# A change to a kernel

A Trainium2 kernel in raw Bass for eight cores. Each change is traced through the code before it is run; then its result is given, and at the end why.

## The inputs

From the reference program:

~~~python
kernel_name = 'mk_sandwich_d1_jaxref_4096_1839da'
def setup_inputs(seed: int = 0):
    np.random.seed(seed)
    _w = jnp.asarray
    def _L0_attn_setup():
        import math
        import jax, jax.numpy as jnp
        import numpy as np
        NUM_HEADS = 32
        HIDDEN = 4096
        HEAD_DIM = HIDDEN // NUM_HEADS
        NEG_INF = -1e+30
        def _alibi_slopes(n: int) -> jnp.ndarray:
            cp2 = 2 ** math.floor(math.log2(n))
            base = 2.0 ** (-2.0 ** (-(math.log2(cp2) - 3)))
            slopes = base ** np.arange(1, cp2 + 1, dtype=np.float64)
            if cp2 != n:
                extra_base = 2.0 ** (-2.0 ** (-(math.log2(2 * cp2) - 3)))
                rem = min(cp2, n - cp2)
                extra = extra_base ** np.arange(1, 1 + 2 * rem, 2, dtype=np.float64)
                slopes = np.concatenate([slopes, extra])
            return jnp.asarray(slopes, dtype=jnp.float32)
        key = jax.random.key(seed)
        k1, k2, k3 = jax.random.split(key, 3)
        B, S = (2, 2048)
        hidden_states = jax.random.normal(k1, (B, S, HIDDEN), dtype=jnp.float32)
        Wqkv = jax.random.normal(k2, (HIDDEN, NUM_HEADS * HEAD_DIM + 2 * HEAD_DIM), dtype=jnp.float32) * 0.02
        Wo = jax.random.normal(k3, (HIDDEN, HIDDEN), dtype=jnp.float32) * 0.02
        return {'hidden_states': hidden_states, 'Wqkv': Wqkv, 'Wo': Wo}
    _L0_attn_in = _L0_attn_setup()
    def _L0_ffn_setup():
        import jax, jax.numpy as jnp
        import numpy as np
        import math
        D = 4096
        TOKENS = (4, 2048)
        P = 0.8
        def conn_dense(kernel, x):
            w = jnp.where(kernel, jnp.asarray(1.0, x.dtype), jnp.asarray(-1.0, x.dtype))
            return x @ w
        def ei_dense(x, kernel, scale, p):
            in_dim = x.shape[-1]
            ne = round(in_dim * p)
            x_exc = x[..., :ne]
            x_inh = x[..., ne:]
            xx = jnp.concatenate([x_exc, -p / (1.0 - p) * x_inh], axis=-1)
            return scale * conn_dense(kernel, xx)
        key = jax.random.key(seed)
        ks = jax.random.split(key, 4)
        x = jax.random.normal(ks[0], (*TOKENS, D), dtype=jnp.float32)
        k0 = jax.random.bernoulli(ks[1], 0.5, (D, D))
        k1 = jax.random.bernoulli(ks[2], 0.5, (D, D))
        k2 = jax.random.bernoulli(ks[3], 0.5, (D, D))
        s = jnp.asarray(1.0 / math.sqrt(D), dtype=jnp.float32)
        return {'x': x, 'k0': k0, 's0': s, 'k1': k1, 's1': s, 'k2': k2, 's2': s}
    _L0_ffn_in = _L0_ffn_setup()
    _d = {
        "L0_attn_hidden_states": _L0_attn_in["hidden_states"],
        "L0_attn_Wqkv": _L0_attn_in["Wqkv"],
        "L0_attn_Wo": _L0_attn_in["Wo"],
        "L0_ffn_k0": _L0_ffn_in["k0"],
        "L0_ffn_s0": _L0_ffn_in["s0"],
        "L0_ffn_k1": _L0_ffn_in["k1"],
        "L0_ffn_s1": _L0_ffn_in["s1"],
        "L0_ffn_k2": _L0_ffn_in["k2"],
        "L0_ffn_s2": _L0_ffn_in["s2"],
    }
    _x0 = _d["L0_attn_hidden_states"]
    _d["L0_attn_hidden_states"] = jax.random.normal(jax.random.fold_in(jax.random.key(seed), 1), (8, 2048, 4096), dtype=_x0.dtype)
    del _x0
    return _d
~~~

## The kernel

This version passes the check below. Parts that the changes do not touch are left out, as marked.

~~~python
import math
import contextlib
import numpy as np
import ml_dtypes
import concourse.bass as bass
import concourse.mybir as mybir
from concourse.bass_utils import run_bass_kernel_spmd
F32 = mybir.dt.float32
BF16 = mybir.dt.bfloat16
U8 = mybir.dt.uint8
AF = mybir.ActivationFunctionType
ALU = mybir.AluOpType
D = 4096
S = 2048
NH = 32
HD = 128
NE = 3277
TB = 512
NB = 4
EPS = 1e-5
SCALE = float(np.float32(HD ** -0.5))
NEG = -1e30
# ... lines 23 to 29 stand in the diff
    return [float(np.float32(base ** (h + 1))) for h in range(NH)]
SLOPES = _slopes()
def _tier(h):
    if h < 4:
        return 64
    if h < 8:
        return 128
    if h < 12:
        return 256
    return 512
def _subtiles(h, qq, kt):
    qs = max(0, kt * 128 - qq * 512)
    T = _tier(h)
    qg0 = qq * 512 + qs
    qg_end = (qq + 1) * 512
    subs = []
    q = qg0
    while q < qg_end:
        q_hi = min(qg_end, (q // T + 1) * T)
        subs.append((q - qg0, q_hi - q, kt * 128 - (q_hi - 1)))
        q = q_hi
    return qs, 512 - qs, subs
def _plan_ebias():
    cols = {}
    for h in range(NH):
        for qq in range(4):
            for kt in range(4 * qq + 4):
                for _, _, delta in _subtiles(h, qq, kt)[2]:
                    cols.setdefault((h, delta), len(cols))
    tab = np.zeros((128, max(1, len(cols))), dtype=np.float32)
    p = np.arange(128, dtype=np.float64)
    for (h, delta), c in cols.items():
        tab[:, c] = (SLOPES[h] * (p + delta)).astype(np.float32)
    return cols, tab
EB_COLS, EB_TAB = _plan_ebias()
ORDER = [("qkv", 0), ("wo", 0),
         ("qkv", 1), ("f1", 0), ("f2", 0), ("f3", 0), ("wo", 1),
         ("qkv", 2), ("f1", 1), ("f2", 1), ("f3", 1), ("wo", 2),
         ("qkv", 3), ("f1", 2), ("f2", 2), ("wo", 3), ("f3", 2),
         ("f1", 3), ("f2", 3), ("f3", 3)]
LN_AT = {("wo", 0): [(0, 1)], ("qkv", 1): [(1, 0)], ("wo", 1): [(0, 2)],
         ("qkv", 2): [(1, 1)], ("wo", 2): [(0, 3)], ("qkv", 3): [(1, 2)],
         ("f3", 2): [(1, 3)]}
LN2_AT = {("wo", 1): 0, ("wo", 2): 1, ("f1", 3): 2}
ATT_AT = {("f1", 0): 1, ("f1", 1): 2, ("f1", 2): 3}
QKV_ORDER = [32, 33] + list(range(32))
NTILES = {"qkv": 34, "wo": 32, "f1": 32, "f2": 32, "f3": 32}
BASE, AFFB, EVAB, EVDB = {}, {}, {}, {}
_n = _a = _ea = _ed = 0
for _st in ORDER:
    BASE[_st], AFFB[_st], EVAB[_st], EVDB[_st] = _n, _a, _ea, _ed
    _n += NTILES[_st[0]]
    _a += 32 if _st[0] in ("f1", "f2", "f3") else 0
    _ea += NTILES[_st[0]] if _st[0] in ("qkv", "wo", "f3") else 0
    _ed += 32 if _st[0] in ("f1", "f2") else 0
NT_ALL = _n
LNI = {(0, 0): 0}
for _st in ORDER:
    for _l in LN_AT.get(_st, []):
        LNI[_l] = len(LNI)
XUSE = [(0, 0, tl) for tl in range(4)]
for _st in ORDER:
    if _st in LN2_AT:
        XUSE += [(2, LN2_AT[_st], tl) for tl in range(4)]
    for _k, _i in LN_AT.get(_st, []):
        XUSE += [(_k, _i, tl) for tl in range(4)]
XUSE += [(2, 3, tl) for tl in range(4)]
XI = {use: n for n, use in enumerate(XUSE)}
N1 = {use: n for n, use in enumerate([x for x in XUSE if x[0] == 1])}
N2 = {use: n for n, use in enumerate([x for x in XUSE if x[0] == 2])}
RQ = {}
for _tl in range(4):
    RQ["x", 0, 0, _tl] = len(RQ)
for _st in ORDER:
    if _st[0] == "qkv" and _st[1] > 0:
        RQ["y", _st[1] - 1] = len(RQ)
    if _st == ("f3", 2):
        RQ["y", 3] = len(RQ)
    if _st in LN2_AT:
        RQ["f", LN2_AT[_st]] = len(RQ)
    for _k, _i in LN_AT.get(_st, []):
        for _tl in range(4):
            RQ["x", _k, _i, _tl] = len(RQ)
RQ["f", 3] = len(RQ)
# ... lines 114 to 129 stand in the diff
    ATT_BASE[_i] = _j
    _j += len(att_steps(_i))
def diag_count(i):
    return sum(NH * 4 for _ in range(i))
def t_slots(stage):
    if stage in LN2_AT:
        return [15 + 5 * tl for tl in range(4)], [13 + 5 * tl for tl in range(4)]
    return [6 + 6 * tl for tl in range(4)], [4 + 6 * tl for tl in range(4)]
def build_program():
    nc = bass.Bass("TRN2", target_bir_lowering=False)
    x_h = nc.dram_tensor("x", [S, D], F32, kind="ExternalInput").ap()
    wq_h = nc.dram_tensor("wq", [34, 128, D], F32, kind="ExternalInput").ap()
    wo_h = nc.dram_tensor("wo", [32, 128, D], F32, kind="ExternalInput").ap()
    k_h = [nc.dram_tensor(f"k{n}", [32, 128, D], U8, kind="ExternalInput").ap()
# ... lines 144 to 150 stand in the diff
    eb_h = nc.dram_tensor("ebias", [128, EB_TAB.shape[1]], F32,
                          kind="ExternalInput").ap()
    x1_h = nc.dram_tensor("x1sp", [S, D], F32, kind="Internal").ap()
    out_h = nc.dram_tensor("out", [S, D], F32, kind="ExternalOutput").ap()
    ctx = contextlib.ExitStack()
    def sbt(name, shape, dt):
        return ctx.enter_context(nc.sbuf_tensor(name, shape, dt))
    Xb = sbt("Xb", [128, 32 * TB], BF16)
    Qb = sbt("Qb", [128, 32 * TB], BF16)
# ... lines 160 to 174 stand in the diff
    sv1 = sbt("sv1", [1, 4], F32)
    svec = sbt("svec", [128, 12], F32)
    cst = sbt("cst", [128, 2], F32)
    bnx = sbt("bnx", [128, 8, 6], F32)
    mvx = sbt("mvx", [128, 2, 2], F32)
    lnx = sbt("lnx", [128, 4], F32)
    rsx = sbt("rsx", [128, 2], F32)
    bny = sbt("bny", [128, 4, 8, 6], F32)
    mvy = sbt("mvy", [128, 4, 2], F32)
    rsy = sbt("rsy", [128, 4], F32)
    c1 = sbt("c1", [128, 4, 4], F32)
    bnf = sbt("bnf", [128, 4, 8, 6], F32)
    mvf = sbt("mvf", [128, 4, 2], F32)
    rsf = sbt("rsf", [128, 4], F32)
    cc = sbt("cc", [128, 4], F32)
    cm = sbt("cm", [128, 4], F32)
# ... lines 191 to 197 stand in the diff
    sIni = sem("sIni")
    sW = [sem(f"sW{n}") for n in range(NS)]
    sAff = sem("sAff")
    sTile = sem("sTile")
    sEvA = sem("sEvA")
    sEvD = sem("sEvD")
    sST = sem("sST")
# ... lines 205 to 210 stand in the diff
    sZN = sem("sZN")
    sTr = sem("sTr")
    sTev = sem("sTev")
    sXL = [sem("sXL0"), sem("sXL1")]
    sX1 = sem("sX1")
    sX1S = [sem("sX1S0"), sem("sX1S1")]
    sO2 = sem("sO2")
    sOUT = [sem("sOUT0"), sem("sOUT1")]
    def fm(buf, c):
        return buf[:, c * TB:(c + 1) * TB]
    def tm(buf, tl, lo, hi):
        return buf[:, tl * D + lo:tl * D + hi]
    def t_dst(buf, r, tl):
        return buf[:, :].rearrange("p (c n) -> p c n", n=TB)[
            :, r * 8:r * 8 + 8, tl * 128:(tl + 1) * 128]
    LN_DST = {0: Xb, 1: Vx}
    def ln_dst(kind, i):
        return Qb if (kind, i) == (1, 3) else LN_DST[kind]
    class Once:
        def __init__(self, e):
            self.e = e
            self.seen = {}
        def wait_ge(self, s, v):
            if v > self.seen.get(id(s), 0):
                self.seen[id(s)] = v
                self.e.wait_ge(s, v)
    with ctx:
# ... lines 238 to 256 stand in the diff
                v.tensor_scalar(svec[:, 4:6], svec[:, 0:2], 2.0, None, ALU.mult)
                v.tensor_scalar(svec[:, 6:7], svec[:, 2:3], 1.0, None, ALU.mult)
                v.tensor_scalar(svec[:, 7:9], svec[:, 0:2], 2.0 * EI, None, ALU.mult)
        with nc.Block() as blk:
            @blk.gpsimd
            def _(gp):
                for stage in ORDER:
                    kind, i = stage
                    for p in range(NTILES[kind]):
                        n = BASE[stage] + p
                        if kind == "qkv":
                            src = wq_h[QKV_ORDER[p]]
                        elif kind == "wo":
                            src = wo_h[p]
                        else:
                            src = k_h[("f1", "f2", "f3").index(kind)][p]
                        if n >= NS:
                            gp.wait_ge(sTile, n - NS + 1)
                        gp.dma_start(out=wst[:, n % NS, :], in_=src
# ... lines 276 to 279 left out
            def _(sy):
                for u, use in enumerate(XUSE):
                    kind, i, tl = use
                    row = i * TB + tl * 128
                    src = x1_h if kind == 2 else x_h
                    for hf in range(2):
# ... lines 286 to 293 left out
                        sy.dma_start(out=xf[:, hf * 2048:(hf + 1) * 2048],
                                     in_=src[row:row + 128,
# ... lines 296 to 308 left out
                                         in_=xf[:, hf * 2048:(hf + 1) * 2048]
                                         ).then_inc(sOUT[hf], 16)
            @blk.tensor
            def _(t):
                tw = Once(t)
                free = {}
                def bank(b):
                    if b in free:
                        tw.wait_ge(*free[b])
                    return pb[b]
                def weight(stage, p):
                    n = BASE[stage] + p
                    if stage[0] in ("f1", "f2", "f3"):
                        tw.wait_ge(sAff, AFFB[stage] + p + 1)
# ... lines 323 to 349 stand in the diff
                    h, kt = steps[j]
                    qs, wd, _ = _subtiles(h, i, kt)
                    g = ATT_BASE[i] + j
                    tw.wait_ge(sEvA, EVAB["qkv", i] + 2 + h + 1)
                    bank(S0 + g % 2)
                    t.matmul(pb[S0 + g % 2][:, 0:wd],
                             KT[:, kt * 128:(kt + 1) * 128],
                             Qb[:, h * TB + qs:(h + 1) * TB],
                             start=True, stop=True).then_inc(sST, 1)
                    free[S0 + g % 2] = (sEXP, g + 1)
                def transposes(kind, i, tl):
                    L = 4 * LNI[kind, i] + tl
                    tw.wait_ge(sZN, L + 1)
                    for r in range(4):
                        b = T0 + r % 2
                        bank(b)
                        for c in range(8):
                            m = t.transpose(pt[b][:, c, :],
                                            zn[:, (r * 8 + c) * 128:
                                               (r * 8 + c + 1) * 128], idt[:])
                        m.then_inc(sTr, 1)
                        free[b] = (sTev, 4 * L + r + 1)
                def beside(stage, p):
                    for kind, i in LN_AT.get(stage, []):
                        for tl, slot in enumerate(t_slots(stage)[0]):
                            if slot == p:
                                transposes(kind, i, tl)
                def feature_major(stage, src, due, ai, off, fo):
                    kind, i = stage
                    for p in range(NTILES[kind]):
                        w = weight(stage, p)
                        b = (BASE[stage] + p) % 2
                        bank(b)
                        if fo == 33 and p == 1:
                            for tl in range(4):
                                for c in range(32):
                                    m = t.matmul(
                                        pb[b][:, tl * 128:(tl + 1) * 128],
                                        src[:, c * TB + tl * 128:
                                            c * TB + tl * 128 + 128],
                                        w[:, c * 128:(c + 1) * 128],
                                        start=(c == 0), stop=(c == 31))
                        else:
                            for c in range(32):
                                if kind == "f2" and p == 0 and c >= 29:
                                    tw.wait_ge(sEvD, EVDB["f1", i] + c + 1)
                                m = t.matmul(pb[b][:, :],
                                             w[:, c * 128:(c + 1) * 128],
# ... lines 398 to 407 stand in the diff
                        else:
                            free[b] = (sEvD, EVDB[stage] + p + 1)
                        beside(stage, p)
                def token_major(stage, src):
                    kind, i = stage
                    for s in range(8):
                        for g in range(4):
                            p = 4 * s + g
# ... lines 416 to 422 stand in the diff
                                b = (4 * s + tl) % 6
                                if g == 0:
                                    bank(b)
                                for ii in range(8):
                                    c = g * 8 + ii
                                    m = t.matmul(
                                        pb[b][:, :],
                                        src[:, c * TB + tl * 128:
                                            c * TB + tl * 128 + 128],
                                        w[:, ii * 512:(ii + 1) * 512],
                                        start=(c == 0), stop=(c == 31))
# ... lines 434 to 461 stand in the diff
                        token_major(stage, Vx)
            @blk.vector
            def _(v):
                vw = Once(v)
                done = {"aff": 0}
                def affine_to(kidx):
                    while done["aff"] < kidx:
                        a = done["aff"]
                        st = [x for x in ORDER if x[0] in ("f1", "f2", "f3")
                              and AFFB[x] <= a < AFFB[x] + 32][0]
                        n = BASE[st] + a - AFFB[st]
                        vw.wait_ge(sW[n % NS], 16 * (n // NS + 1))
                        v.tensor_scalar(wst[:, n % NS, :], wst[:, n % NS, :],
                                        2.0, -1.0, ALU.mult, ALU.add
# ... lines 476 to 486 left out
                def normalise(use):
                    kind, i, tl = use
                    L = 4 * LNI[kind, i] + tl
                    vw.wait_ge(sRs, RQ["x", kind, i, tl] + 1)
                    if L > 0:
                        vw.wait_ge(sTr, 4 * L)
                    v.tensor_scalar(zn[:, :], xf[:, :], mvx[:, L % 2, 0:1],
                                    rsx[:, L % 2:L % 2 + 1],
                                    ALU.subtract, ALU.mult).then_inc(sZN, 1)
                def ln0(i):
                    for tl in range(4):
                        use = (0, i, tl)
                        vw.wait_ge(sXL[0], 16 * (XI[use] + 1))
                        vw.wait_ge(sXL[1], 16 * (XI[use] + 1))
# ... lines 501 to 504 left out
                def ln1(i):
                    vw.wait_ge(sRs, RQ["y", i] + 1)
                    v.scalar_tensor_tensor(c1[:, i, :], mvy[:, :, 0], -1.0,
                                           rsy[:, :], ALU.mult, ALU.mult)
                    for tl in range(4):
                        use = (1, i, tl)
                        for hf in range(2):
                            vw.wait_ge(sXL[hf], 16 * (XI[use] + 1))
                            lo, hi = hf * 2048, (hf + 1) * 2048
                            v.scalar_tensor_tensor(
                                xf[:, lo:hi], tm(Ub, tl, lo, hi),
                                rsy[:, tl:tl + 1], xf[:, lo:hi],
                                ALU.mult, ALU.add).then_inc(sX1, 1)
# ... lines 518 to 523 left out
                def ln2(i):
                    vw.wait_ge(sRs, RQ["f", i] + 1)
                    v.scalar_tensor_tensor(cm[:, :], mvf[:, :, 0], -1.0,
                                           rsf[:, :], ALU.mult, ALU.mult)
# ... lines 528 to 530 left out
                    for tl in range(4):
                        for hf in range(2):
                            vw.wait_ge(sXL[hf], 16 * (XI[2, i, tl] + 1))
                            lo, hi = hf * 2048, (hf + 1) * 2048
                            v.scalar_tensor_tensor(
                                xf[:, lo:hi], tm(Xb, tl, lo, hi),
                                rsf[:, tl:tl + 1], xf[:, lo:hi],
                                ALU.mult, ALU.add)
                            v.drain()
                            v.tensor_scalar(xf[:, lo:hi], xf[:, lo:hi],
                                            cc[:, tl:tl + 1], None, ALU.add
                                            ).then_inc(sO2, 1)
                            yield
                def att_mask(i, j):
                    steps = att_steps(i)
                    if j < len(steps):
                        h, kt = steps[j]
                        g = ATT_BASE[i] + j
                        if kt >= 4 * i:
                            vw.wait_ge(sST, g + 1)
                            v.tensor_tensor(pb[S0 + g % 2][:, 0:128],
                                            pb[S0 + g % 2][:, 0:128],
# ... lines 553 to 566 stand in the diff
                    ps = pb[(BASE[stage] + p) % 2]
                    if p < 26:
                        m = v.tensor_scalar(fm(dst, p), ps[:, :],
                                            svec[:, 4 + layer:5 + layer], 0.0,
                                            ALU.mult, ALU.max)
                        if p == 25:
                            v.drain()
                            m = v.tensor_scalar(fm(dst, p), fm(dst, p), cs[:, 0:1],
                                                None, ALU.mult)
                    else:
                        m = v.tensor_scalar(fm(dst, p), ps[:, :],
                                            svec[:, 7 + layer:8 + layer], 0.0,
                                            ALU.mult, ALU.min)
                    m.then_inc(sEvD, 1)
                def slice_stats(stage, s, src, st):
                    for tl in range(4):
                        vw.wait_ge(sEvA, EVAB[stage] + 4 * s + tl + 1)
                        v.bn_stats(st[:, tl, s, :], tm(src, tl, s * 512, (s + 1) * 512))
                def whole_stats(st, mv):
                    v.drain()
                    for tl in range(4):
                        m = v.bn_aggr(mv[:, tl, :],
                                      st[:, tl, :, :].rearrange("p a b -> p (a b)"))
# ... lines 590 to 609 stand in the diff
                        dst = Ub if kind == "f1" else Vx
                        affine_to(AFFB[stage] + 2)
# ... lines 612 to 627 stand in the diff
                        if stage in LN2_AT:
                            sides.append(ln2(LN2_AT[stage]))
                        for k, li in LN_AT.get(stage, []):
                            sides.append(ln0(li) if k == 0 else ln1(li))
                        if kind == "f3":
                            affine_to(AFFB[stage] + 2)
                        for s in range(8):
                            for g in range(4):
                                if kind == "f3":
                                    affine_to(min(AFFB[stage] + 4 * s + g + 3,
                                                  AFFB[stage] + 32))
                                if g == 1 and s > 0:
                                    slice_stats(stage, s - 1, src, st)
                                p = 4 * s + g
# ... lines 642 to 644 left out
                                for side in sides:
                                    if next(side, 1) is None:
                                        break
                        for side in sides:
                            for _ in side:
                                pass
                        slice_stats(stage, 7, src, st)
                        whole_stats(st, mv)
                for _ in ln2(3):
                    pass
            @blk.scalar
            def _(s):
                sw = Once(s)
                def rstd(key, var, dst):
# ... lines 659 to 662 left out
                    s.activation(dst, lnx[:, 0:n], AF.Exp, scale=cst[:, 1:2]
# ... lines 664 to 668 left out
                def t_evac(kind, i, tl):
                    L = 4 * LNI[kind, i] + tl
                    for r in range(4):
                        sw.wait_ge(sTr, 4 * L + r + 1)
                        s.activation(t_dst(ln_dst(kind, i), r, tl),
                                     pt[T0 + r % 2][:, :, :], AF.Identity
                                     ).then_inc(sTev, 1)
                def beside(stage, p):
                    for kind, i in LN_AT.get(stage, []):
# ... lines 678 to 682 left out
                                rstd_row(kind, i, tl)
                def exps(i, j):
                    h, kt = att_steps(i)[j]
                    qs, wd, subs = _subtiles(h, i, kt)
                    g = ATT_BASE[i] + j
                    sw.wait_ge(sST, g + 1)
                    if kt >= 4 * i:
                        sw.wait_ge(sMSK, diag_count(i) + 4 * h + kt - 4 * i + 1)
                    sw.wait_ge(sPV, g - 3)
                    for off, w, delta in subs:
                        col = EB_COLS[h, delta]
                        m = s.activation(PT[:, g % 4, off:off + w],
                                         pb[S0 + g % 2][:, off:off + w],
                                         AF.Exp, bias=eb[:, col:col + 1], scale=SCALE)
                    m.then_inc(sEXP, 1)
# ... lines 698 to 711 stand in the diff
                            if p == 0:
                                m = s.activation(KT[:, i * TB:(i + 1) * TB],
# ... lines 714 to 720 stand in the diff
                                m = s.activation(fm(Qb, p - 2), ps[:, :], AF.Identity)
                            m.then_inc(sEvA, 1)
                            if p == 0 and i > 0:
                                rstd(("y", i - 1), mvy[:, :, 1], rsy[:, :])
                            beside(stage, p)
                        if i == 0:
                            for j in range(120, 128):
                                exps(0, j)
# ... lines 729 to 742 stand in the diff
                            for g in range(4):
                                p = 4 * sl + g
                                if g == 3:
                                    sw.wait_ge(sTile, BASE[stage] + p + 1)
                                    for tl in range(4):
                                        b = (4 * sl + tl) % 6
                                        if kind == "wo":
                                            m = s.activation(
                                                tm(dst, tl, sl * 512, sl * 512 + 512),
                                                pb[b][:, :], AF.Identity)
                                        else:
                                            m = s.activation(
                                                tm(dst, tl, sl * 512, sl * 512 + 512),
                                                pb[b][:, :], AF.Identity,
                                                scale=svec[:, 6:7])
                                        m.then_inc(sEvA, 1)
                                if p == 0 and stage in LN2_AT:
                                    rstd(("f", LN2_AT[stage]), mvf[:, :, 1], rsf[:, :])
                                if p == 0 and stage == ("f3", 2):
                                    rstd(("y", 3), mvy[:, :, 1], rsy[:, :])
                                beside(stage, p)
                rstd(("f", 3), mvf[:, :, 1], rsf[:, :])
# ... lines 765 to 778 stand in the diff
        w.reshape(32, 128, nf, 128).transpose(2, 1, 0, 3)).reshape(nf, 128, D)
def _by_slices(w):
    return np.ascontiguousarray(
        w.reshape(4, 8, 128, 8, 512).transpose(3, 0, 2, 1, 4)).reshape(32, 128, D)
def kernel(L0_attn_hidden_states, L0_attn_Wqkv, L0_attn_Wo,
           L0_ffn_k0, L0_ffn_s0, L0_ffn_k1, L0_ffn_s1, L0_ffn_k2, L0_ffn_s2):
    x = np.ascontiguousarray(np.asarray(L0_attn_hidden_states, dtype=np.float32))
    wq = _by_features(np.asarray(L0_attn_Wqkv, dtype=np.float32))
    wo = _by_slices(np.asarray(L0_attn_Wo, dtype=np.float32))
    k0 = _by_features(np.asarray(L0_ffn_k0).view(np.uint8))
    k1 = _by_features(np.asarray(L0_ffn_k1).view(np.uint8))
    k2 = _by_slices(np.asarray(L0_ffn_k2).view(np.uint8))
    sv = np.zeros((1, 4), dtype=np.float32)
# ... lines 792 to 801 stand in the diff
    out = np.stack([r["out"] for r in res.results], axis=0)
    return out.astype(np.float32)
~~~

## The check

Each version is built for the chip and then run in the instruction-level simulator with its race detector on. The run must end, and the outputs must be finite and agree with the reference within bounds. A version can fail by a data race, a semaphore race, a deadlock, NaN or inf, wrong values, a read of memory that it has not written, or a refusal by the build. The simulator fills memory that was never written with NaN and refuses most reads of bytes that still belong to an earlier tile. The race detector takes semaphore waits and drains, with what follows from them, as order. Queue order serves between TensorE's matmuls and transposes, except in the row-tile case below; on another engine it does not order a compute instruction's write after an earlier compute instruction's read, whatever the distance. It also counts as data races, when nothing orders them, two engines on one PSUM bank and 32-partition quadrant, reads included; two matmuls from different row tiles of one tiling mode into one bank and quadrant; and two Pool instructions in which different Q7 cores both read or both write the same 16 partitions, the cores being counted from each operand's start partition. A wait on an engine's compute instruction covers its earlier compute instructions. Most reads of SBUF or PSUM bytes last written under another tensor's name are refused, padding included.

## Change 1, to the kernel above

~~~diff
--- before.py
+++ after.py
@@ -23,7 +23,8 @@
 EI = -4.0
 NS = 4
 S0, S1 = 2, 3
-PV0, DN0 = 4, 6
+PV0 = 4
+VW = 132
 T0 = 6
 def _slopes():
     base = 2.0 ** (-2.0 ** (-(math.log2(32) - 3)))
@@ -114,16 +115,29 @@
 def att_steps(i):
     return [(h, kt) for h in range(NH) for kt in range(4 * i + 4)]
 def att_due(i):
-    out = {}
+    steps, turn, move = {}, {}, {}
     n = len(att_steps(i))
-    if i == 0:
-        for j in range(n):
-            out.setdefault((4 + j // 4, 2 * (j % 4) + 1), []).append(j)
-        return out
-    for j in range(n):
-        m = j * 506 // n
-        out.setdefault((m // 8, m % 8), []).append(j)
-    return out
+    for j in range(n + 2):
+        if i == 0:
+            at = 8 * (4 + j // 4) + 2 * (j % 4) + 1
+        else:
+            at = j * 500 // (n + 2)
+        steps.setdefault((at // 8, at % 8), []).append(j)
+        h = head_end(i, j - 2)
+        if h is not None:
+            m = at + 2
+            while m % 8 != 3:
+                m += 1
+            turn.setdefault((m // 8, 3), []).append(h)
+            move.setdefault((m // 8, 5), []).append(h)
+    return steps, turn, move
+def head_end(i, j):
+    steps = att_steps(i)
+    if 0 <= j < len(steps) and steps[j][1] == 4 * i + 3:
+        return steps[j][0]
+    return None
+LATE0 = [h for (slot, _), hs in att_due(0)[1].items() if slot > 33 for h in hs]
+NO_ATT = ({}, {}, {})
 ATT_BASE = {}
 _j = 0
 for _i in range(4):
@@ -144,7 +158,6 @@
            for n in range(3)]
     sv_h = nc.dram_tensor("svals", [1, 4], F32, kind="ExternalInput").ap()
     id_h = nc.dram_tensor("ident", [128, 128], BF16, kind="ExternalInput").ap()
-    on_h = nc.dram_tensor("ones128", [128, 128], BF16, kind="ExternalInput").ap()
     onr_h = nc.dram_tensor("onesrow", [1, 128], F32, kind="ExternalInput").ap()
     tri_h = nc.dram_tensor("tri", [128, 128], F32, kind="ExternalInput").ap()
     cs_h = nc.dram_tensor("cs", [128, 1], F32, kind="ExternalInput").ap()
@@ -160,15 +173,15 @@
     Ub = sbt("Ub", [128, 32 * TB], BF16)
     Vx = sbt("Vx", [128, 32 * TB], BF16)
     KT = sbt("KT", [128, S], BF16)
-    Vb = sbt("Vb", [128, 16, 128], BF16)
+    Vb = sbt("Vb", [128, 16, VW], BF16)
     wst = sbt("wst", [128, NS, D], BF16)
     xf = sbt("xf", [128, D], F32)
     zn = sbt("zn", [128, D], BF16)
     PT = sbt("PT", [128, 4, TB], BF16)
-    DR = sbt("DR", [128, TB], F32)
+    At = sbt("At", [128, 2, 4, 128], BF16)
+    rc = sbt("rc", [128, 4], F32)
     eb = sbt("eb_sb", [128, EB_TAB.shape[1]], F32)
     idt = sbt("idt", [128, 128], BF16)
-    on1 = sbt("on1", [128, 128], BF16)
     onr = sbt("onr", [1, 128], F32)
     tri = sbt("tri_sb", [128, 128], F32)
     cs = sbt("cs_sb", [128, 1], F32)
@@ -191,7 +204,7 @@
     pb = [ctx.enter_context(nc.psum_tensor(f"pb{n}", [128, 512], F32))
           for n in range(8)]
     pt = {n: pb[n].ap().bitcast(BF16).rearrange("p (c n) -> p c n", n=128)
-          for n in (T0, T0 + 1)}
+          for n in (0, 1, T0, T0 + 1)}
     def sem(name):
         return ctx.enter_context(nc.semaphore(name))
     sCon = sem("sCon")
@@ -205,6 +218,8 @@
     sMSK = sem("sMSK")
     sEXP = sem("sEXP")
     sPV = sem("sPV")
+    sNM = sem("sNM")
+    sAT = sem("sAT")
     sATe = sem("sATe")
     sMv = sem("sMv")
     sRs = sem("sRs")
@@ -238,19 +253,20 @@
         with nc.Block() as blk:
             @blk.sync
             def _(sy):
-                for dst, src in ((idt[:], id_h), (on1[:], on_h), (onr[:], onr_h),
+                for dst, src in ((idt[:], id_h), (onr[:], onr_h),
                                  (tri[:], tri_h), (cs[:], cs_h), (eb[:], eb_h),
                                  (sv1[:], sv_h)):
                     sy.dma_start(out=dst, in_=src).then_inc(sCon, 16)
             @blk.tensor
             def _(t):
-                t.wait_ge(sCon, 7 * 16)
+                t.wait_ge(sCon, 6 * 16)
                 t.matmul(pb[0][:, 0:4], onr[:, :], sv1[0:1, 0:4],
                          start=True, stop=True).then_inc(sIni, 1)
             @blk.vector
             def _(v):
                 v.memset(cst[:, 0:1], EPS)
                 v.memset(cst[:, 1:2], -0.5)
+                v.memset(Vb[:, :, 128:129], 1.0)
                 v.wait_ge(sIni, 1)
                 v.tensor_scalar(svec[:, 0:4], pb[0][:, 0:4], 1.0, None, ALU.mult)
                 v.drain()
@@ -323,27 +339,33 @@
                     else:
                         tw.wait_ge(sW[n % NS], 16 * (n // NS + 1))
                     return wst[:, n % NS, :]
-                def pv_den(i, j):
+                def pv(i, j):
                     h, kt = att_steps(i)[j]
                     qs, wd, _ = _subtiles(h, i, kt)
                     g = ATT_BASE[i] + j
                     hh = i * NH + h
-                    last = kt == 4 * i + 3
-                    if kt == 0:
-                        bank(DN0 + hh % 2)
-                        bank(PV0 + hh % 2)
                     tw.wait_ge(sEXP, g + 1)
-                    t.matmul(pb[DN0 + hh % 2][:, qs:512], on1[:, :],
-                             PT[:, g % 4, 0:wd], start=(kt == 0), stop=last)
-                    t.matmul(pb[PV0 + hh % 2][:, qs:512], Vb[:, kt, :],
-                             PT[:, g % 4, 0:wd], start=(kt == 0), stop=last
-                             ).then_inc(sPV, 1)
-                    if last:
-                        free[DN0 + hh % 2] = (sATe, 2 * hh + 1)
-                        free[PV0 + hh % 2] = (sATe, 2 * hh + 2)
+                    for q in range(qs // 128, 4):
+                        if kt == 0:
+                            bank(PV0 + q)
+                        m = t.matmul(pb[PV0 + q][:, 0:129],
+                                     PT[:, g % 4, q * 128 - qs:q * 128 - qs + 128],
+                                     Vb[:, kt, 0:129],
+                                     start=(kt == 0), stop=(kt == 4 * i + q))
+                        if kt == 4 * i + q:
+                            free[PV0 + q] = (sNM, 4 * hh + q + 1)
+                    m.then_inc(sPV, 1)
+                def att_transpose(i, h, b):
+                    hh = i * NH + h
+                    tw.wait_ge(sNM, 4 * hh + 4)
+                    bank(b)
+                    for q in range(4):
+                        m = t.transpose(pt[b][:, q, :], At[:, hh % 2, q, :], idt[:])
+                    m.then_inc(sAT, 1)
+                    free[b] = (sATe, hh + 1)
                 def att(i, j):
                     if j >= 2:
-                        pv_den(i, j - 2)
+                        pv(i, j - 2)
                     steps = att_steps(i)
                     if j >= len(steps):
                         return
@@ -398,10 +420,12 @@
                                              fm(src, c),
                                              start=(c == 0), stop=(c == 31))
                                 if c % 4 == 3 and c < 31:
-                                    for j in due.get((off + p, c // 4), []):
+                                    for j in due[0].get((off + p, c // 4), []):
                                         att(ai, j)
+                                    for h in due[1].get((off + p, c // 4), []):
+                                        att_transpose(ai, h, 1 - b)
                         m.then_inc(sTile, 1)
-                        for j in due.get((off + p, 7), []):
+                        for j in due[0].get((off + p, 7), []):
                             att(ai, j)
                         if kind == "qkv":
                             free[b] = (sEvA, EVAB[stage] + p + 1)
@@ -416,7 +440,7 @@
                             w = weight(stage, p)
                             if s == 0:
                                 if kind == "wo":
-                                    tw.wait_ge(sATe, 2 * (i * NH + 8 * (g + 1)))
+                                    tw.wait_ge(sATe, i * NH + 8 * (g + 1))
                                 else:
                                     tw.wait_ge(sEvD, EVDB["f2", i] + 8 * (g + 1))
                             for tl in range(4):
@@ -434,28 +458,28 @@
                                 if g == 3:
                                     free[b] = (sEvA, EVAB[stage] + 4 * s + tl + 1)
                             m.then_inc(sTile, 1)
+                            if stage == ("wo", 0) and p == 0:
+                                for n, h in enumerate(LATE0):
+                                    att_transpose(0, h, T0 + n % 2)
                             beside(stage, p)
                 for tl in range(4):
                     transposes(0, 0, tl)
-                due, ai = {}, None
+                due, ai = NO_ATT, None
                 for stage in ORDER:
                     kind, i = stage
                     if kind == "qkv":
                         tw.wait_ge(sTev, 16 * (LNI[0, i] + 1))
-                        feature_major(stage, Xb, att_due(0) if i == 0 else {}, 0, 0, 33)
+                        feature_major(stage, Xb, att_due(0) if i == 0 else NO_ATT, 0, 0, 33)
                         if i == 0:
                             for j in range(120, 130):
                                 att(0, j)
                     elif kind == "f1":
                         tw.wait_ge(sTev, 16 * (LNI[1, i] + 1))
                         ai = ATT_AT.get(stage)
-                        due = att_due(ai) if ai else {}
+                        due = att_due(ai) if ai else NO_ATT
                         feature_major(stage, ln_dst(1, i), due, ai, 0, 0)
                     elif kind == "f2":
                         feature_major(stage, Ub, due, ai, 32, 0)
-                        if ai:
-                            for j in range(2):
-                                att(ai, len(att_steps(ai)) + j)
                     elif kind == "wo":
                         token_major(stage, Qb)
                     else:
@@ -553,14 +577,22 @@
                                             tri[:], ALU.add).then_inc(sMSK, 1)
                     if j >= 2:
                         h, kt = steps[j - 2]
-                        if kt == 4 * i + 3:
-                            hh = i * NH + h
+                        q = kt - 4 * i
+                        hh = i * NH + h
+                        if q == 0 and hh >= 2:
+                            vw.wait_ge(sAT, hh - 1)
+                        if q >= 0:
                             vw.wait_ge(sPV, ATT_BASE[i] + j - 1)
-                            v.reciprocal(DR[:, :], pb[DN0 + hh % 2][:, :]
-                                         ).then_inc(sATe, 1)
+                            v.reciprocal(rc[:, q:q + 1], pb[PV0 + q][:, 128:129])
                             v.drain()
-                            v.tensor_tensor(fm(Qb, h), pb[PV0 + hh % 2][:, :],
-                                            DR[:, :], ALU.mult).then_inc(sATe, 1)
+                            v.tensor_scalar(At[:, hh % 2, q, :], pb[PV0 + q][:, 0:128],
+                                            rc[:, q:q + 1], None, ALU.mult
+                                            ).then_inc(sNM, 1)
+                def att_move(i, h, b):
+                    vw.wait_ge(sAT, i * NH + h + 1)
+                    v.tensor_scalar(fm(Qb, h).rearrange("p (q n) -> p q n", n=128),
+                                    pt[b][:, 0:4, :], 1.0, None, ALU.mult
+                                    ).then_inc(sATe, 1)
                 def hidden(stage, dst, p):
                     vw.wait_ge(sTile, BASE[stage] + p + 1)
                     layer = ("f1", "f2").index(stage[0])
@@ -590,20 +622,29 @@
                     m.then_inc(sMv, 1)
                 for _ in ln0(0):
                     pass
-                due, ai = {}, None
+                due, ai = NO_ATT, None
                 for stage in ORDER:
                     kind, i = stage
                     if kind == "qkv":
                         if i == 0:
-                            for j in range(130):
+                            due = att_due(0)
+                            for p in range(34):
+                                for e in range(8):
+                                    for j in due[0].get((p, e), []):
+                                        att_mask(0, j)
+                                    for h in due[2].get((p, e), []):
+                                        att_move(0, h, 1 - (BASE[stage] + p) % 2)
+                            for j in range(120, 130):
                                 att_mask(0, j)
+                            for n, h in enumerate(LATE0):
+                                att_move(0, h, T0 + n % 2)
                         else:
                             for _ in ln1(i - 1):
                                 pass
                     elif kind in ("f1", "f2"):
                         if kind == "f1":
                             ai = ATT_AT.get(stage)
-                            due = att_due(ai) if ai else {}
+                            due = att_due(ai) if ai else NO_ATT
                         side = ln2(LN2_AT[stage]) if stage in LN2_AT else iter(())
                         off = 0 if kind == "f1" else 32
                         ahead = 32 if stage == ("f2", 2) else 34
@@ -612,16 +653,15 @@
                         for p in range(32):
                             affine_to(AFFB[stage] + min(p + 3, ahead))
                             for e in range(8):
-                                for j in due.get((off + p, e), []):
+                                for j in due[0].get((off + p, e), []):
                                     att_mask(ai, j)
+                                for h in due[2].get((off + p, e), []):
+                                    att_move(ai, h, 1 - (BASE[stage] + p) % 2)
                             hidden(stage, dst, p)
                             if p >= 2 and p % 3 == 0:
                                 next(side, None)
                         for _ in side:
                             pass
-                        if kind == "f2" and ai:
-                            for j in range(2):
-                                att_mask(ai, len(att_steps(ai)) + j)
                     else:
                         src, st, mv = (Ub, bny, mvy) if kind == "wo" else (Xb, bnf, mvf)
                         sides = []
@@ -698,14 +738,14 @@
                 for tl in range(4):
                     rstd_row(0, 0, tl)
                     t_evac(0, 0, tl)
-                due, ai = {}, None
+                due, ai = NO_ATT, None
                 for stage in ORDER:
                     kind, i = stage
                     if kind == "qkv":
-                        due = att_due(0) if i == 0 else {}
+                        due = att_due(0) if i == 0 else NO_ATT
                         for p in range(34):
                             for e in range(8):
-                                for j in due.get((p, e), []):
+                                for j in due[0].get((p, e), []):
                                     exps(0, j)
                             sw.wait_ge(sTile, BASE[stage] + p + 1)
                             ps = pb[(BASE[stage] + p) % 2]
@@ -714,7 +754,7 @@
                                                  ps[:, :], AF.Identity)
                             elif p == 1:
                                 m = s.activation(
-                                    Vb[:, 4 * i:4 * i + 4, :],
+                                    Vb[:, 4 * i:4 * i + 4, 0:128],
                                     ps[:, :].rearrange("p (a b) -> p a b", b=128),
                                     AF.Identity)
                             else:
@@ -729,14 +769,15 @@
                     elif kind in ("f1", "f2"):
                         if kind == "f1":
                             ai = ATT_AT.get(stage)
-                            due = att_due(ai) if ai else {}
+                            due = att_due(ai) if ai else NO_ATT
                         if stage in LN2_AT:
                             rstd(("f", LN2_AT[stage]), mvf[:, :, 1], rsf[:, :])
                         off = 0 if kind == "f1" else 32
                         for p in range(32):
                             for e in range(8):
-                                for j in due.get((off + p, e), []):
-                                    exps(ai, j)
+                                for j in due[0].get((off + p, e), []):
+                                    if j < len(att_steps(ai)):
+                                        exps(ai, j)
                     else:
                         dst = Ub if kind == "wo" else Xb
                         for sl in range(8):
@@ -765,14 +806,13 @@
     return nc
 def _consts():
     ident = np.eye(128, dtype=ml_dtypes.bfloat16)
-    ones128 = np.ones((128, 128), dtype=ml_dtypes.bfloat16)
     onesrow = np.ones((1, 128), dtype=np.float32)
     pp = np.arange(128)
     tri = np.where(pp[:, None] > pp[None, :], np.float32(NEG),
                    np.float32(0.0)).astype(np.float32)
     cs = np.where(25 * 128 + pp[:, None] < NE, np.float32(1.0),
                   np.float32(EI)).astype(np.float32)
-    return ident, ones128, onesrow, tri, cs
+    return ident, onesrow, tri, cs
 def _by_features(w):
     nf = w.shape[1] // 128
     return np.ascontiguousarray(
@@ -792,10 +832,10 @@
     sv[0, 0] = np.float32(L0_ffn_s0)
     sv[0, 1] = np.float32(L0_ffn_s1)
     sv[0, 2] = np.float32(L0_ffn_s2)
-    ident, ones128, onesrow, tri, cs = _consts()
+    ident, onesrow, tri, cs = _consts()
     nc = build_program()
     base = dict(wq=wq, wo=wo, k0=k0, k1=k1, k2=k2, svals=sv,
-                ident=ident, ones128=ones128, onesrow=onesrow, tri=tri,
+                ident=ident, onesrow=onesrow, tri=tri,
                 cs=cs, ebias=EB_TAB)
     in_maps = [dict(base, x=np.ascontiguousarray(x[c])) for c in range(8)]
     res = run_bass_kernel_spmd(nc, in_maps, core_ids=list(range(8)))
~~~

### Trace

1. The diff in order.
 - Constants: `DN0` goes, `VW = 132` comes.
 - `att_due` now returns three maps (steps, turn, move); `head_end`, `LATE0` and `NO_ATT` are new.
 - The ones128 input goes; `Vb` is widened to 132; `DR` and `on1` are replaced by `At` and `rc`.
 - `pt` views are added on banks 0 and 1; semaphores `sNM` and `sAT` are new.
 - Setup: six constant loads, wait 6*16, memset of `Vb[:, :, 128:129]`.
 - TensorE: `pv` writes banks 4..7, one per 128-query block; `att_transpose` goes into bank `1 - b`, or into T0 + n % 2 for `LATE0`; `wo` waits `sATe` in single counts.
 - VectorE: `att_mask` normalises into `At`; `att_move` copies to `Qb`.
 - ScalarE: new due maps, V written to columns 0:128, exps guarded by `j < len`.
 - Host: constants trimmed.

2. Setup. The load list is idt, onr, tri, cs, eb, sv1, which is six loads, so `6 * 16` matches. The ones column of `Vb` is written in the setup Block under the name `Vb`, and the V evacuation touches only 0:128. Per partition, `At` adds 2048 bytes, `rc` 16 and `Vb` 128, while `DR` frees 2048 and `on1` 256. SBUF shrinks.

3. Is `pv` legal and consistent? For kt = 4i + d, `qs` = 128d, so q runs from d to 3 and the PT slice starts at q*128 - qs >= 0. Each output is [128, 129] fp32, 516 bytes in one bank. Block q starts at kt = 0 and stops at kt = 4i + q, the last key tile that reaches it. Four groups stand open at once but in four banks, so the Trainium skill's PSUM rule about one `first_mm` clearing another group's bits is not touched.

4. Banks 6 and 7 serve LN transposes and PV. `free[b]` always carries the last reader: `sTev` after LN, `sNM` after PV, `sATe` after a late transpose. Each new user calls `bank(b)`. On VectorE, a read of block q waits `sPV >= ATT_BASE + j - 1`, which covers pv of step j-2. A reuse of `rc[:, q]` has drains of other blocks between it and the earlier read. This closes.

5. Transposes into bank `1 - b` during tile p: `bank(1-b)` waits for the evacuation of p-1, then `free[1-b] = (sATe, hh+1)` holds back tile p+1. ScalarE evacuates p-1 after the exps of slot p-1, whose score matmuls TensorE issued in slot p-1. No cycle there.

6. The schedule for i = 0, where n = 128 and j runs 0..129. Head h ends at step 4h+3, so `head_end(0, j-2)` fires at j = 4h+5. Then at = 8*(4 + (4h+5)//4) + 3 = 8*(5+h) + 3. m = at + 2 has residue 5, and the loop carries it to 8*(6+h) + 3. Turn is (6+h, 3) and move is (6+h, 5).
 - h = 0: slot 6.
 - h = 27: slot 33, the last tile of qkv.
 - h = 28: slot 34, beyond 33. So `LATE0` = [28, 29, 30, 31].

7. The reuse guard for `At`: `if q == 0 and hh >= 2: vw.wait_ge(sAT, hh - 1)`. For i = 0, q = 0 of head h comes at j = 4h+2, slot (4+h, 5). Head h-2 is turned at (4+h, 3), earlier in TensorE order.
 - Head 2: wait sAT >= 1; head 0 is turned at (6, 3) and the wait stands at (6, 5). It is met.
 - Head 15: wait 14; head 13 is turned at (19, 3) and the wait stands at (19, 5). It is met.
 - Head 29: j = 118, slot 33, e = 5, wait 28; head 27 is turned at (33, 3). It is met.

8. Question: who meets the guard for head 30? It falls at j = 122, in VectorE's tail loop `for j in range(120, 130): att_mask(0, j)`, and asks for sAT >= 29, which is head 28's transpose. Only `att_transpose` increments `sAT`. After the qkv tiles it stands at 28, for heads 0..27. Head 28 is in `LATE0`, and those transposes are issued in `token_major` under `if stage == ("wo", 0) and p == 0:`, after that tile's matmuls. TensorE reaches that point only after `for j in range(120, 130): att(0, j)`.

9. Can TensorE pass that tail without VectorE? VectorE at `att_mask(0, 122)` first adds the triangle, bringing sMSK to 123, and then stops at sAT >= 29.
 - `att(0, 123)`: pv(121) needs sEXP 122; step 121 is masked, so it passes, and score 123 is issued.
 - `att(0, 124)`: pv(122) needs sEXP 123; mask 122 is done, so it passes.
 - `att(0, 125)`: pv(123) does `tw.wait_ge(sEXP, 124)`. ScalarE's `exps(0, 123)` waits for sMSK at 0 + 4*30 + 3 - 0 + 1 = 124. That increment is in `att_mask(0, 123)`, behind VectorE's stopped wait.
 So VectorE waits for TensorE's head-28 transpose, TensorE waits for ScalarE's exp 123, and ScalarE waits for VectorE's mask 123.

10. Does anything break the ring? `att_move` for late heads follows the tail loop on VectorE and does not raise `sAT`. The lines left out in VectorE lie in affine, LN and f3 code, and every use of `sAT` is printed. Head 28's transpose itself needs only `sNM >= 116`, already reached at j = 117, but it stands later in TensorE's stream, and a wait blocks the stream in order. The ring depends on no timing.

11. Remaining places. For i >= 1, at = j*500//(n+2) with n = 256, 384 or 512 puts the last steps at about 499, slot 62, and turn and move at slot 63 at the latest, inside f2's 64 slots. Those stages come after the stopped point.

12. Weighing: no earlier race shows in the first attention pass, since `Qb`, `At` and the PSUM banks carry waits. An operand refusal is not suggested by the shapes: the 129-column fp32 outputs and the bf16 transposes fit their banks. The stop in the tail of the first qkv stage is certain on every schedule, so the forecast is that the run hangs with VectorE at sAT >= 29.

Verdict before the run: it deadlocks (chance of passing: 3 in 100).

### Result

The version deadlocked.

~~~text
DeadlockException: Deadlock detected!
simulate(): machine quiescent with 5 timeline(s) still parked — deadlock:
  Core 0: ACT waits for DVE, DVE waits for PE, PE waits for ACT.
  Core 0: ACT is stuck at I-39906 (EventSemaphore, just before kernel.py:734): sMSK (Sem111) is 123 and must be >= 124. DVE I-34191 (TensorTensor, kernel.py:575) would add 1, but comes 6 instructions after I-34185, where DVE is stuck; 388 more instructions would add to it.
  Core 0: DVE is stuck at I-34185 (EventSemaphore, just before kernel.py:586): sAT (Sem115) is 28 and must be >= 29. PE I-4008 (Matmult, kernel.py:363) would add 1, but comes 61 instructions after I-3947, where PE is stuck; 99 more instructions would add to it.
  Core 0: PE is stuck at I-3947 (EventSemaphore, just before kernel.py:351): sEXP (Sem112) is 123 and must be >= 124. ACT I-39908 (Activation, kernel.py:734) would add 1, but comes 2 instructions after I-39906, where ACT is stuck; 1156 more instructions would add to it.
  Core 0: SP is stuck at I-1398 (EventSemaphore, just before kernel.py:310): sZN (Sem119) is 4 and must be >= 5. DVE I-34249 (TensorScalarPtr, kernel.py:517) would add 1, but comes 64 instructions after I-34185, where DVE is stuck; 27 more instructions would add to it.
  Core 0: PL is stuck at I-156 (EventSemaphore, just before kernel.py:291): sTile (Sem107) is 34 and must be >= 35. PE I-4003 (Matmult, kernel.py:452) would add 1, but comes 56 instructions after I-3947, where PE is stuck; 613 more instructions would add to it.
~~~

## Trying a fix

Steps 8 and 9 found this ring. DVE's `sAT` wait, 28 against 29, is the guard of head 30; PE's `sEXP` wait for 124 is `pv` of step 123; ACT's `sMSK` wait for 124 is its `exps`. Head 28's transpose must precede that, in bank 0 or 1, since 6 and 7 still hold PV sums.

~~~diff
--- before.py
+++ after.py
@@ -459,7 +459,4 @@
                                     free[b] = (sEvA, EVAB[stage] + 4 * s + tl + 1)
                             m.then_inc(sTile, 1)
-                            if stage == ("wo", 0) and p == 0:
-                                for n, h in enumerate(LATE0):
-                                    att_transpose(0, h, T0 + n % 2)
                             beside(stage, p)
                 for tl in range(4):
@@ -474,4 +471,7 @@
                             for j in range(120, 130):
                                 att(0, j)
+                                for n, h in enumerate(LATE0):
+                                    if j == min(4 * h + 8, 129):
+                                        att_transpose(0, h, n % 2)
                     elif kind == "f1":
                         tw.wait_ge(sTev, 16 * (LNI[1, i] + 1))
@@ -637,6 +637,7 @@
                             for j in range(120, 130):
                                 att_mask(0, j)
-                            for n, h in enumerate(LATE0):
-                                att_move(0, h, T0 + n % 2)
+                                for n, h in enumerate(LATE0):
+                                    if j == min(4 * h + 8, 129):
+                                        att_move(0, h, n % 2)
                         else:
                             for _ in ln1(i - 1):
~~~

Heads 28 to 31 turn and move after j = 120, 124, 128 and 129. The guards at j = 122 and 126 need `sAT` 29 and 30, both supplied earlier. Bank 0 waits for head 27's move, bank 1 for tile 33's evacuation, and later users for `sATe`. The total of 32 per block stays. The remaining risk is a fault in the later attention passes, which the deadlock kept from running; their guards recount cleanly. Chance of passing: 85 in 100.

The patched version passed the check.

The pass confirms that the ring is gone and that the later attention passes hold in the simulator (the patched version was not run on a chip). The patch cures the fault: guard, transposes and moves remain. It gives up the late transposes' place behind the first `wo` tile, so that tile now also waits for `sNM` 128 in head 31's `att_transpose`, and its `bank(0)` and `bank(1)` ask for `sATe` 31 and 32, although the wait written in `token_major` asks only for 8. No other printed place needs mending.

## Why change 1 failed

The rule is in `if q == 0 and hh >= 2: vw.wait_ge(sAT, hh - 1)`: a wait that guards reuse of `At[:, hh % 2]` can be met only if TensorE can issue head h-2's transpose without anything that VectorE does after that wait. Before the change each head's result went straight into its own columns, `fm(Qb, h)`, with no transpose and no such guard. A chip would hang too: the Trainium skill's hang page lists an unsatisfiable set of semaphore waits as a kernel-level cause (not run).

The trace in hindsight. The forecast was right, and steps 6 to 9 decided it; they hold on a recount and agree with the message.

Step 5 is false as worded for f1 and f2: "ScalarE evacuates p-1" holds in qkv, while in f1 and f2 VectorE's `hidden` empties that bank. Step 11's "f2's 64 slots" is also wrong as worded: f1 and f2 have 32 tiles each, and slot 63 is f2's last.

Step 10's claim about left-out lines holds: `sAT` is new in this diff, so no unchanged line can use it, and the message's counts for it (28 reached, 1 named, 99 more) add up to the 128 head transposes of the four passes. The failing run stopped before the later attention passes. The patched version leaves their schedule as it was and passes, which bears out the conclusions of steps 5 and 11 there. Step 10's "needs only `sNM >= 116`" is false as worded: that covers the data in `At`, but at its printed place the transpose also calls `bank(6)`, where `free` asks for `sNM` 127 after head 31's `pv`. The ring does not depend on this. No second fault showed.

To carry over. When a change adds a buffer-reuse wait and defers some of the increments to a later stage, count the increments issued before each tail wait, and check that the ones a wait needs do not stand behind work that needs something the waiting engine does only after that wait.
